# A change to a kernel

A Trainium2 kernel in Tile. Each change is traced through the code before it is run; then its result is given, and at the end why.

## The inputs

The reference program's inputs, by name, type and shape:

~~~text
x: float32 [64, 128, 128]
ctx_768: float32 [64, 77, 96]
L0_xattn_w_q: float32 [128, 1024]
L0_xattn_w_kv: float32 [96, 2048]
L0_xattn_w_out: float32 [1024, 128]
L0_xattn_b_out: float32 [128]
L0_ffn_router_w: float32 [8, 128]
L0_ffn_w1: float32 [8, 176, 128]
L0_ffn_w2: float32 [8, 128, 176]
L0_ffn_w3: float32 [8, 176, 128]
L0_ffn_sw1: float32 [176, 128]
L0_ffn_sw2: float32 [128, 176]
L0_ffn_sw3: float32 [176, 128]
~~~

## The kernel

This version passes the check below. Lines that stand in the diff are not repeated here, as marked.

~~~python
from contextlib import ExitStack
import concourse.bass as bass
import concourse.tile as tile
from concourse import mybir
# ... lines 5 to 10 stand in the diff
B, NQ, D = 64, 128, 128
NKV, DC = 77, 96
KP = 96
NH, HD = 16, 64
INNER = NH * HD
NT = NH * KP // 128
# ... lines 17 to 30 stand in the diff
def xattn_moe_kernel(
    ctx: ExitStack,
    tc: tile.TileContext,
    x: bass.AP,
    ctxT: bass.AP,
    wqT: bass.AP,
    wkT: bass.AP,
    wvT: bass.AP,
# ... lines 39 to 129 stand in the diff
            for k in range(4):
                h = 4 * q + k
                nc.tensor.matmul(pw[:, k * D : (k + 1) * D], left[:, h, :], right[:, h, :], start=True, stop=True)
            to = dst[:, 4 * q : 4 * q + 4, :].rearrange("p h d -> p (h d)")
            if q % 2 == 0:
# ... lines 135 to 203 stand in the diff
                    )
                dst = vo[:, i::3, :]
                src = pv.rearrange("p (m d) -> p m d", d=D)
                if i == 1:
# ... lines 208 to 371 stand in the diff
        "wqT": a["L0_xattn_w_q"].T,
        "wkT": a["L0_xattn_w_kv"][:, :INNER].T,
        "wvT": a["L0_xattn_w_kv"][:, INNER:].T,
# ... lines 375 to 385 stand in the diff
    import concourse.bacc as _bacc
    import concourse.tile as _tile
    from concourse.bass_utils import run_bass_kernel_spmd as _run
    nc = _bacc.Bacc("TRN2", target_bir_lowering=False, num_devices=1)
    arrays, args = {}, []
    for name, v in _laid_out(inputs).items():
        v = _np.ascontiguousarray(v)
        arrays[f"in_{name}_dram"] = v
        args.append(nc.dram_tensor(f"in_{name}_dram", v.shape, mybir.dt.from_np(v.dtype), kind="ExternalInput").ap())
    out = nc.dram_tensor("out_0_dram", (B, NQ, D), F32, kind="ExternalOutput").ap()
    with _tile.TileContext(nc) as tc:
        xattn_moe_kernel(tc, *args, out)
    r = _run(nc, [arrays], core_ids=[0])
    return r.results[0]["out_0_dram"]
~~~

## The check

Each version is built for the chip and then run in the instruction-level simulator with its race detector on. The run must end, and the outputs must be finite and agree with the reference within bounds. A version can fail by a data race, a semaphore race, a deadlock, NaN or inf, wrong values, a read of memory that it has not written, or a refusal by the build. The simulator fills memory that was never written with NaN and refuses most reads of bytes that still belong to an earlier tile. Tile gives a tile its slot at its first write; tiles of one tag take their slots in the order in which the code first writes them, while other ready work may be reordered; a deadlock over slots is found when the kernel is built.

## Change 1, to the kernel above

~~~diff
--- before.py
+++ after.py
@@ -5,6 +5,8 @@
 from concourse._compat import with_exitstack
 from concourse.masks import make_identity
 F32 = mybir.dt.float32
+BF16 = mybir.dt.bfloat16
+I32 = mybir.dt.int32
 AF = mybir.ActivationFunctionType
 ALU = mybir.AluOpType
 AX = mybir.AxisListType
@@ -17,14 +19,22 @@
 E, I = 8, 176
 IR = I - 128
 HI = 64 + IR
-NPAIR = E // 2
+W1, W3, WR, W2F, W2R, WALL = 0, 128, 256, 256 + HI, 384 + HI, 512 + HI
 G = 4
 NG = B // G
+SETS = (5, 5, 4, 2)
+QUAD = 4
+def n_quads(n):
+    return -(-(2 * n * G * NQ // 128 + E - 1) // QUAD)
 T = G * NQ
 TK = G * NKV
 EPS = 1e-5
 AHEAD = 2
 NAT = 4
+NHR = 2
+NX1 = 12
+DW = D + 2
+NOWHERE = 1e6
 LEAST = 2.0**-126
 SCALE = HD ** -0.5
 @with_exitstack
@@ -39,91 +49,90 @@
     w_out: bass.AP,
     b_out: bass.AP,
     rwT: bass.AP,
-    w13: bass.AP,
-    w2f: bass.AP,
-    w2r: bass.AP,
-    sw13: bass.AP,
-    sw2: bass.AP,
+    wx: bass.AP,
+    wsh: bass.AP,
     out: bass.AP,
 ):
     nc = tc.nc
     PSUM = bass.MemoryType.PSUM
     const = ctx.enter_context(tc.tile_pool(name="const", bufs=1))
     grp = ctx.enter_context(tc.tile_pool(name="grp", bufs=2))
-    bat = ctx.enter_context(tc.tile_pool(name="bat", bufs=2))
-    ffn = ctx.enter_context(tc.tile_pool(name="ffn", bufs=2))
+    dram = ctx.enter_context(tc.tile_pool(name="dram", bufs=1, space=bass.MemoryType.DRAM))
     small = ctx.enter_context(tc.tile_pool(name="small", bufs=3))
-    ps_s = ctx.enter_context(tc.tile_pool(name="ps_s", bufs=2, space=PSUM))
-    ps_g = ctx.enter_context(tc.tile_pool(name="ps_g", bufs=4, space=PSUM))
-    ident = const.tile([128, 128], F32, name="ident")
-    make_identity(nc, ident)
-    mhalf = const.tile([128, G], F32, name="mhalf")
-    nc.gpsimd.memset(mhalf, -0.5)
-    rank = const.tile([128, G, E], F32, name="rank")
-    for e in range(E):
-        nc.gpsimd.memset(rank[:, :, e : e + 1], float(E - e))
-    wqT_sb = const.tile([HD, NH, D], F32, name="wqT_sb")
-    wkT_sb = const.tile([HD, NH, DC], F32, name="wkT_sb")
-    wkq_sb = const.tile([DC, NH, D], F32, name="wkq_sb")
-    wvT_sb = const.tile([HD, NH, DC], F32, name="wvT_sb")
-    wvo_sb = const.tile([DC, NH, D], F32, name="wvo_sb")
-    wo_sb = const.tile([HD, NH, D], F32, name="wo_sb")
-    bo_sb = const.tile([128, D], F32, name="bo_sb")
-    rw_sb = const.tile([D, E], F32, name="rw_sb")
-    w13_sb = const.tile([D, NPAIR, 6, 128], F32, name="w13_sb")
-    w2f_sb = const.tile([128, E, D], F32, name="w2f_sb")
-    w2r_sb = const.tile([HI, NPAIR, 2 * D], F32, name="w2r_sb")
-    sw13_sb = const.tile([D, 2 * I], F32, name="sw13_sb")
-    sw2f_sb = const.tile([128, D], F32, name="sw2f_sb")
-    sw2r_sb = const.tile([IR, D], F32, name="sw2r_sb")
+    ps_s = ctx.enter_context(tc.tile_pool(name="ps_s", bufs=1, space=PSUM))
+    ps_g = ctx.enter_context(tc.tile_pool(name="ps_g", bufs=6, space=PSUM))
+    fold = tc.alloc_tile_pool(name="fold", bufs=1)
+    wqT_sb = fold.tile([HD, NH, D], F32, name="wqT_sb")
+    wkT_sb = fold.tile([HD, NH, DC], F32, name="wkT_sb")
+    wvT_sb = fold.tile([HD, NH, DC], F32, name="wvT_sb")
+    wo_sb = fold.tile([HD, NH, D], F32, name="wo_sb")
+    nc.sync.dma_start(out=wkT_sb, in_=wkT.rearrange("(h p) d -> p h d", p=HD))
+    nc.scalar.dma_start(out=wqT_sb, in_=wqT.rearrange("(h p) d -> p h d", p=HD))
     def load_inputs(g):
         xg = grp.tile([128, G, D], F32, tag="xg", name=f"xg_{g}", bufs=3)
         nc.sync.dma_start(out=xg, in_=x[g * G : (g + 1) * G].rearrange("b t d -> t b d"))
         cT = grp.tile([DC, G, KP], F32, tag="cT", name=f"cT_{g}", bufs=3)
         nc.sync.dma_start(out=cT, in_=ctxT[:, g * G : (g + 1) * G, :])
         return xg, cT
+    inputs = {0: load_inputs(0)}
+    nc.scalar.dma_start(out=wvT_sb, in_=wvT.rearrange("(h p) d -> p h d", p=HD))
+    nc.sync.dma_start(out=wo_sb, in_=w_out.rearrange("(h p) d -> p h d", p=HD))
+    bo_sb = const.tile([128, D], F32, name="bo_sb")
+    rw_sb = const.tile([D, E], F32, name="rw_sb")
+    wsh_sb = const.tile([128, WALL], F32, name="wsh_sb")
+    nc.scalar.dma_start(out=bo_sb, in_=b_out.rearrange("(o d) -> o d", o=1).broadcast_to([128, D]))
+    nc.sync.dma_start(out=rw_sb, in_=rwT)
+    nc.sync.dma_start(out=wsh_sb, in_=wsh)
+    ident = const.tile([128, 128], F32, name="ident")
+    make_identity(nc, ident)
+    mhalf = const.tile([128, G], F32, name="mhalf")
+    nc.gpsimd.memset(mhalf, -0.5)
     ats = []
     for i in range(NAT):
         a = const.tile([128, 8, KP], F32, name=f"at_{i}")
         nc.gpsimd.memset(a, 0.0)
         ats.append(a)
-    first = load_inputs(0)
-    nc.scalar.dma_start(out=wqT_sb, in_=wqT.rearrange("(h p) d -> p h d", p=HD))
-    nc.gpsimd.dma_start(out=wkT_sb, in_=wkT.rearrange("(h p) d -> p h d", p=HD))
-    nc.gpsimd.dma_start(out=wvT_sb, in_=wvT.rearrange("(h p) d -> p h d", p=HD))
-    nc.scalar.dma_start(out=wo_sb, in_=w_out.rearrange("(h p) d -> p h d", p=HD))
-    nc.scalar.dma_start(out=bo_sb, in_=b_out.rearrange("(o d) -> o d", o=1).broadcast_to([128, D]))
-    nc.gpsimd.dma_start(out=rw_sb, in_=rwT)
-    nc.gpsimd.dma_start(out=w13_sb, in_=w13)
-    nc.gpsimd.dma_start(out=w2f_sb, in_=w2f)
-    nc.gpsimd.dma_start(out=w2r_sb, in_=w2r)
-    nc.gpsimd.dma_start(out=sw13_sb, in_=sw13)
-    nc.gpsimd.dma_start(out=sw2f_sb, in_=sw2[:128])
-    nc.gpsimd.dma_start(out=sw2r_sb, in_=sw2[128:])
+    most = max(SETS)
+    rows = most * T + 128
+    nb = QUAD * n_quads(most)
+    rank = const.tile([128, G, E], F32, name="rank")
+    upto = const.tile([128, E, E], F32, name="upto")
+    first_row = const.tile([128, E], F32, name="first_row")
+    block_no = const.tile([128, nb], F32, name="block_no")
+    block_row = const.tile([128, nb], F32, name="block_row")
+    ones = const.tile([128, 128], BF16, name="ones")
+    before = const.tile([128, 128], BF16, name="before")
+    dest = const.tile([128, most, 2 * G], F32, name="dest")
+    spare = const.tile([128, nb], F32, name="spare")
+    hrs = [const.tile([128, T], F32, name=f"hr_{i}") for i in range(NHR)]
+    nobody = const.tile([128, DW], F32, name="nobody")
+    def iota(to, pattern, base, step):
+        nc.gpsimd.iota(to, pattern, base=base, channel_multiplier=step, allow_small_or_imprecise_dtypes=True)
+    def more_constants():
+        for e in range(E):
+            nc.gpsimd.memset(rank[:, :, e : e + 1], float(E - e))
+        nc.gpsimd.memset(upto, 0.0)
+        for e in range(E):
+            nc.gpsimd.memset(upto[:, e, : e + 1], 1.0)
+            nc.gpsimd.memset(first_row[:, e : e + 1], float(e * rows))
+        iota(block_no, [[1, nb]], 0, 0)
+        iota(block_row, [[128, nb]], 0, 0)
+        nc.gpsimd.memset(ones, 1.0)
+        nc.gpsimd.affine_select(before, ones, [[1, 128]], ALU.is_gt, 0.0, base=0, channel_multiplier=-1)
+        iota(dest.rearrange("p j k -> p (j k)"), [[128, most * 2 * G]], 0, 1)
+        iota(spare, [[128, nb]], most * 2 * T, 1)
+        for h in hrs:
+            nc.gpsimd.memset(h, 0.0)
+        nc.gpsimd.memset(nobody, 0.0)
+        nc.gpsimd.memset(nobody[:, D : D + 1], NOWHERE)
+        for to in sent:
+            nc.sync.dma_start(out=to[E * rows :, :], in_=nobody)
+    sent = [dram.tile([E * rows + 128, DW], F32, name=f"sent_{i}") for i in range(len(SETS))]
+    answers = [dram.tile([most * 2 * T + nb * 128, D], F32, name=f"answers_{i}") for i in range(len(SETS))]
+    wkq_sb = const.tile([DC, NH, D], F32, name="wkq_sb")
+    wvo_sb = const.tile([DC, NH, D], F32, name="wvo_sb")
     def bank(name, p=128):
         return ps_g.tile([128, 512], F32, tag="g", name=name)[:p]
-    def layernorm_T(src, tag, name):
-        st = small.tile([128, G, 6], F32, tag="st", name=f"st_{name}")
-        mv = small.tile([128, G, 2], F32, tag="mv", name=f"mv_{name}")
-        for b in range(G):
-            nc.vector.bn_stats(st[:, b, :], src[:, b, :])
-        for b in range(G):
-            nc.vector.bn_aggr(mv[:, b, :], st[:, b, :])
-        ve = small.tile([128, G], F32, tag="ve", name=f"ve_{name}")
-        nc.vector.tensor_scalar(ve, mv[:, :, 1], EPS, None, ALU.add)
-        rs = small.tile([128, G], F32, tag="rs", name=f"rs_{name}")
-        nc.gpsimd.tensor_tensor(rs, ve, mhalf, ALU.pow)
-        xn = grp.tile([128, G, D], F32, tag="xn", name=f"xn_{name}")
-        for b in range(G):
-            nc.vector.tensor_scalar(
-                xn[:, b, :], src[:, b, :], mv[:, b, 0:1], rs[:, b : b + 1], ALU.subtract, ALU.mult
-            )
-        pt = bank(f"pxT_{name}")
-        for b in range(G):
-            nc.tensor.transpose(pt[:, b * 128 : (b + 1) * 128], xn[:, b, :], ident)
-        xT = grp.tile([D, T], F32, tag=tag, name=f"{tag}_{name}")
-        nc.scalar.copy(xT, pt)
-        return xT
     def fold_weights(dst, left, right, name):
         for q in range(NH // 4):
             pw = bank(f"{name}_{q}", DC)
@@ -135,69 +144,106 @@
                 nc.scalar.copy(to, pw)
             else:
                 nc.vector.tensor_copy(to, pw)
-    def project(g, xg, cT):
-        xb = grp.tile([128, G, D], F32, tag="xb", name=f"xb_{g}")
-        nc.gpsimd.tensor_tensor(
-            xb, xg, bo_sb.rearrange("p (o d) -> p o d", o=1).broadcast_to([128, G, D]), ALU.add
-        )
-        kx = grp.tile([D, NH, TK], F32, tag="kx", name=f"kx_{g}")
-        xnT = None
-        for h in range(NH):
-            pk = bank(f"pk_{g}_{h}")
+    fold_weights(wkq_sb, wkT_sb, wqT_sb, "pwq")
+    fold_weights(wvo_sb, wvT_sb, wo_sb, "pwv")
+    fold.release()
+    bat = ctx.enter_context(tc.tile_pool(name="bat", bufs=2))
+    ffn = ctx.enter_context(tc.tile_pool(name="ffn", bufs=2))
+    per_set = ctx.enter_context(tc.tile_pool(name="per_set", bufs=2))
+    class Norm:
+        def __init__(self, name, src):
+            self.name, self.src = name, src
+        def stats(self):
+            st = small.tile([128, G, 6], F32, tag="st", name=f"st_{self.name}")
+            self.mv = small.tile([128, G, 2], F32, tag="mv", name=f"mv_{self.name}")
+            for b in range(G):
+                nc.vector.bn_stats(st[:, b, :], self.src[:, b, :])
+            for b in range(G):
+                nc.vector.bn_aggr(self.mv[:, b, :], st[:, b, :])
+            ve = small.tile([128, G], F32, tag="ve", name=f"ve_{self.name}")
+            nc.vector.tensor_scalar(ve, self.mv[:, :, 1], EPS, None, ALU.add)
+            self.rs = small.tile([128, G], F32, tag="rs", name=f"rs_{self.name}")
+            nc.gpsimd.tensor_tensor(self.rs, ve, mhalf, ALU.pow)
+        def scale(self, to):
+            self.to = to
+            for b in range(G):
+                nc.vector.tensor_scalar(
+                    to[:, b, :], self.src[:, b, :], self.mv[:, b, 0:1], self.rs[:, b : b + 1], ALU.subtract, ALU.mult
+                )
+        def transposed(self, tag):
+            pt = bank(f"pxT_{self.name}")
+            for b in range(G):
+                nc.tensor.transpose(pt[:, b * 128 : (b + 1) * 128], self.to[:, b, :], ident)
+            xT = grp.tile([D, T], F32, tag=tag, name=f"{tag}_{self.name}")
+            nc.scalar.copy(xT, pt)
+            return xT
+    def over_keys(a):
+        return a.rearrange("p r (j o) -> p r j o", o=1).broadcast_to([128, 2, 4, NKV])
+    class Attention:
+        def __init__(self, g):
+            self.g = g
+            self.xg, self.cT = inputs.pop(g)
+            self.norm = Norm(f"a{g}", self.xg)
+            self.kx = grp.tile([D, NH, TK], F32, tag="kx", name=f"kx_{g}")
+            self.vo, self.aT, self.at = {}, {}, {}
+        def normed(self):
+            xn = grp.tile([128, G, D], F32, tag="xn", name=f"xn_{self.g}", bufs=1)
+            self.norm.scale(xn)
+        def transpose(self):
+            self.xnT = self.norm.transposed("xnT")
+        def residual(self):
+            self.x1 = grp.tile([128, G, D], F32, tag="x1", name=f"x1_{self.g}", bufs=NX1)
+            nc.gpsimd.tensor_tensor(
+                self.x1, self.xg, bo_sb.rearrange("p (o d) -> p o d", o=1).broadcast_to([128, G, D]), ALU.add
+            )
+        def keys(self, h):
+            pk = bank(f"pk_{self.g}_{h}")
             nc.tensor.matmul(
                 pk[:, :TK].rearrange("p (b k) -> p b k", k=NKV),
                 wkq_sb[:, h, :],
-                cT[:, :, :NKV],
+                self.cT[:, :, :NKV],
                 start=True,
                 stop=True,
             )
-            if h % 2 == 0:
-                nc.scalar.copy(kx[:, h, :], pk[:, :TK])
-            else:
-                nc.vector.tensor_copy(kx[:, h, :], pk[:, :TK])
-            if h == 7:
-                xnT = layernorm_T(xg, "xnT", f"a{g}")
-        return xb, xnT, kx
-    def over_keys(a):
-        return a.rearrange("p r (j o) -> p r j o", o=1).broadcast_to([128, 2, 4, NKV])
-    def attention(g, cT, xb, xnT, kx):
-        x1 = grp.tile([128, G, D], F32, tag="x1", name=f"x1_{g}")
-        held = {}
-        def scores(b, t):
-            n = f"{g}_{b}_{t}"
+            nc.scalar.copy(self.kx[:, h, :], pk[:, :TK])
+        def scores(self, b, t):
+            n = f"{self.g}_{b}_{t}"
             ts, ks = slice(b * NQ, (b + 1) * NQ), slice(b * NKV, (b + 1) * NKV)
             ps = ps_s.tile([128, 2, 512], F32, tag="s", name=f"ps_{n}")
             for r in range(2):
                 h = 8 * t + 4 * r
                 nc.tensor.matmul(
                     ps[:, r, : 4 * NKV].rearrange("p (j k) -> p j k", k=NKV),
-                    xnT[:, ts],
-                    kx[:, h : h + 4, ks],
+                    self.xnT[:, ts],
+                    self.kx[:, h : h + 4, ks],
                     start=True,
                     stop=True,
                 )
             sc = ps[:, :, : 4 * NKV].rearrange("p r (j k) -> p r j k", k=NKV)
             mx = small.tile([128, 2, 4], F32, tag="mx", name=f"mx_{n}")
             nc.vector.tensor_reduce(mx, sc, AX.X, ALU.max)
-            full = ats[(2 * (g * G + b) + t) % NAT]
+            full = ats[(2 * (self.g * G + b) + t) % NAT]
             at = full.rearrange("p (r j) k -> p r j k", r=2)[:, :, :, :NKV]
             nc.vector.tensor_tensor(at, sc, over_keys(mx), ALU.subtract)
             nc.scalar.activation(at, at, AF.Exp, scale=SCALE)
+            self.at[b, t] = full
+        def weights(self, b, t):
+            n = f"{self.g}_{b}_{t}"
+            at = self.at[b, t].rearrange("p (r j) k -> p r j k", r=2)[:, :, :, :NKV]
             sm = small.tile([128, 2, 4], F32, tag="sm", name=f"sm_{n}")
             nc.vector.tensor_reduce(sm, at, AX.X, ALU.add)
             ri = small.tile([128, 2, 4], F32, tag="ri", name=f"ri_{n}")
             nc.vector.reciprocal(ri, sm)
             nc.gpsimd.tensor_tensor(at, at, over_keys(ri), ALU.mult)
-            return full
-        def values(b):
-            vo = bat.tile([128, NT, D], F32, tag="vo", name=f"vo_{g}_{b}", bufs=3)
+        def values(self, b):
+            self.vo[b] = vo = bat.tile([128, NT, D], F32, tag="vo", name=f"vo_{self.g}_{b}")
             for i in range(3):
-                pv = bank(f"pv_{g}_{b}_{i}")
+                pv = bank(f"pv_{self.g}_{b}_{i}")
                 for r in range(4):
                     h, k = divmod(4 * i + r, 3)
                     nc.tensor.matmul(
                         pv[r * 32 : (r + 1) * 32],
-                        cT[:, b, 32 * k : 32 * (k + 1)],
+                        self.cT[:, b, 32 * k : 32 * (k + 1)],
                         wvo_sb[:, h::4, :],
                         start=True,
                         stop=True,
@@ -208,164 +254,442 @@
                     nc.vector.tensor_copy(dst, src)
                 else:
                     nc.scalar.copy(dst, src)
-            aT = bat.tile([128, NT, NQ], F32, tag="aT", name=f"aT_{g}_{b}", bufs=3)
-            return vo, aT
-        def transposed(b, t, at):
-            n = f"{g}_{b}_{t}"
-            aT = held[b][1]
-            keys = at.rearrange("p h k -> p (h k)")
+        def transposes(self, b, t):
+            n = f"{self.g}_{b}_{t}"
+            if t == 0:
+                self.aT[b] = bat.tile([128, NT, NQ], F32, tag="aT", name=f"aT_{self.g}_{b}")
+            aT = self.aT[b]
+            keys = self.at.pop((b, t)).rearrange("p h k -> p (h k)")
             for i, m in enumerate((4, 2)):
                 pa = bank(f"pa_{n}_{i}")
                 for j in range(m):
                     c = 512 * i + 128 * j
                     nc.tensor.transpose(pa[:, j * NQ : (j + 1) * NQ], keys[:, c : c + 128], ident)
                 dst = aT[:, 6 * t + 4 * i : 6 * t + 4 * i + m, :].rearrange("p m q -> p (m q)")
-                if i == 0:
-                    nc.scalar.copy(dst, pa)
-                else:
-                    nc.vector.tensor_copy(dst, pa[:, : m * NQ])
-        def project_out(b):
-            vo, aT = held[b]
-            py = bank(f"py_{g}_{b}")
+                nc.scalar.copy(dst, pa[:, : m * NQ])
+        def out(self, b):
+            vo, aT = self.vo.pop(b), self.aT.pop(b)
+            py = bank(f"py_{self.g}_{b}")
             for m in range(NT):
                 nc.tensor.matmul(py[:, :D], aT[:, m, :], vo[:, m, :], start=(m == 0), stop=(m == NT - 1))
-            nc.vector.tensor_tensor(x1[:, b, :], py[:, :D], xb[:, b, :], ALU.add)
-        units = [(b, t) for b in range(G) for t in range(2)]
-        at = {}
-        for i in range(len(units) + AHEAD + 1):
-            if i < len(units):
-                b, t = units[i]
-                at[i] = scores(b, t)
-                if t == 0:
-                    held[b] = values(b)
-            k = i - AHEAD
-            if 0 <= k < len(units):
-                transposed(*units[k], at.pop(k))
-            k -= 1
-            if 0 <= k < len(units) and units[k][1] == 1:
-                project_out(units[k][0])
-        return x1
-    def gates(g, x2T):
-        shape = [128, G, E]
-        def wide(a):
-            return a.rearrange("p (b o) -> p b o", o=1).broadcast_to(shape)
-        def t3(tag):
-            return small.tile(shape, F32, tag=tag, name=f"{tag}_{g}", bufs=2)
-        def t2(tag):
-            return small.tile([128, G], F32, tag=tag, name=f"{tag}_{g}", bufs=2)
-        pl = bank(f"pl_{g}")
-        for b in range(G):
-            nc.tensor.matmul(
-                pl[:, b * E : (b + 1) * E], x2T[:, b * NQ : (b + 1) * NQ], rw_sb, start=True, stop=True
-            )
-        lg = t3("lg")
-        nc.vector.tensor_copy(lg.rearrange("p b e -> p (b e)"), pl[:, : G * E])
-        m = t2("gm")
-        nc.vector.tensor_reduce(m, lg, AX.X, ALU.max)
-        sc = t3("gsc")
-        nc.vector.tensor_tensor(sc, lg, wide(m), ALU.subtract)
-        nc.scalar.activation(sc, sc, AF.Exp)
-        s = t2("gs")
-        nc.vector.tensor_reduce(s, sc, AX.X, ALU.add)
-        ri = t2("gri")
-        nc.vector.reciprocal(ri, s)
-        nc.vector.tensor_tensor(sc, sc, wide(ri), ALU.mult)
-        nc.vector.scalar_tensor_tensor(sc, sc, LEAST, sc, ALU.is_ge, ALU.mult)
-        def first_max(src, k):
-            mk = t2(f"gm{k}")
+            nc.vector.tensor_tensor(self.x1[:, b, :], py[:, :D], self.x1[:, b, :], ALU.add)
+    def wide(a, shape):
+        return a.rearrange("p (b o) -> p b o", o=1).broadcast_to(shape)
+    def tops(a, shape):
+        return a.rearrange("p (o e) -> p o e", o=1).broadcast_to(shape)
+    class Set:
+        def __init__(self, i, start):
+            self.i, self.start, self.n = i, start, SETS[i]
+            self.quads = n_quads(self.n)
+            self.count = None
+            self.x1 = []
+            self.scatters = []
+            self.answered = []
+    hr_no = [0]
+    def gated(name, up):
+        p1 = bank(f"p1_{name}")
+        up(p1, W1, 128)
+        p3 = bank(f"p3_{name}")
+        up(p3, W3, 128)
+        a = ffn.tile([128, T], F32, tag="a", name=f"a_{name}")
+        nc.scalar.activation(a, p1, AF.Tanh, scale=0.5)
+        u = ffn.tile([128, T], F32, tag="u", name=f"u_{name}")
+        nc.vector.scalar_tensor_tensor(u, a, 1.0, p1, ALU.add, ALU.mult)
+        h = ffn.tile([128, T], F32, tag="h", name=f"h_{name}")
+        nc.vector.tensor_tensor(h, u, p3, ALU.mult)
+        return h
+    def gated_rest(name, up):
+        pr = bank(f"ph_{name}")
+        up(pr, WR, HI)
+        a = ffn.tile([128, T], F32, tag="a", name=f"ar_{name}")
+        nc.scalar.activation(a[:IR], pr[:IR], AF.Tanh, scale=0.5)
+        u = ffn.tile([128, T], F32, tag="u", name=f"ur_{name}")
+        nc.vector.scalar_tensor_tensor(u[64:HI], a[:IR], 1.0, pr[:IR], ALU.add, ALU.mult)
+        hr = hrs[hr_no[0] % NHR]
+        hr_no[0] += 1
+        nc.vector.tensor_tensor(hr[:IR], u[64:HI], pr[64:HI], ALU.mult)
+        return hr
+    class Router:
+        def __init__(self, g, st, x1):
+            self.g, self.st, self.x1 = g, st, x1
+            self.j = len(st.x1)
+            st.x1.append(x1)
+            self.norm = Norm(f"f{g}", x1)
+        def t3(self, tag):
+            return small.tile([128, G, E], F32, tag=tag, name=f"{tag}_{self.g}", bufs=1)
+        def t2(self, tag):
+            return small.tile([128, G], F32, tag=tag, name=f"{tag}_{self.g}", bufs=1)
+        def normed(self):
+            self.pay = grp.tile([128, 2, G, DW], F32, tag="pay", name=f"pay_{self.g}", bufs=1)
+            self.norm.scale(self.pay[:, 0, :, :D])
+        def transpose(self):
+            self.x2T = self.norm.transposed("x2T")
+            nc.scalar.copy(self.pay[:, 1, :, :D], self.pay[:, 0, :, :D])
+        def logits(self):
+            pl = bank(f"pl_{self.g}")
+            for b in range(G):
+                nc.tensor.matmul(
+                    pl[:, b * E : (b + 1) * E], self.x2T[:, b * NQ : (b + 1) * NQ], rw_sb, start=True, stop=True
+                )
+            self.lg = lg = self.t3("lg")
+            nc.vector.tensor_copy(lg.rearrange("p b e -> p (b e)"), pl[:, : G * E])
+            m = self.t2("gm")
+            nc.vector.tensor_reduce(m, lg, AX.X, ALU.max)
+            self.sc = sc = self.t3("gsc")
+            nc.vector.tensor_tensor(sc, lg, wide(m, sc.shape), ALU.subtract)
+            nc.scalar.activation(sc, sc, AF.Exp)
+        def first_max(self, src, k):
+            mk = self.t2(f"gm{k}")
             nc.vector.tensor_reduce(mk, src, AX.X, ALU.max)
-            eq = t3(f"geq{k}")
-            nc.vector.tensor_tensor(eq, src, wide(mk), ALU.is_equal)
+            eq = self.t3(f"geq{k}")
+            nc.vector.tensor_tensor(eq, src, wide(mk, src.shape), ALU.is_equal)
             nc.vector.tensor_tensor(eq, eq, rank, ALU.mult)
-            ik = t2(f"gi{k}")
+            ik = self.t2(f"gi{k}")
             nc.vector.tensor_reduce(ik, eq, AX.X, ALU.max)
-            nc.vector.tensor_tensor(eq, eq, wide(ik), ALU.is_equal)
-            return eq
-        one = first_max(sc, 1)
-        rest = t3("grest")
-        nc.vector.scalar_tensor_tensor(rest, one, -2.0, sc, ALU.mult, ALU.add)
-        two = first_max(rest, 2)
-        gate = t3("gate")
-        nc.vector.tensor_tensor(gate, one, two, ALU.add)
-        nc.vector.tensor_tensor(gate, gate, lg, ALU.mult)
-        return gate
-    def feed_forward(g, x1, x2T, gate):
-        def hidden(p):
-            shared = p == NPAIR
-            hs = []
-            for i in range(2 if shared else 3):
-                if shared:
-                    m = 128 if i == 0 else IR
-                    l1 = sw13_sb[:, i * 128 : i * 128 + m]
-                    l3 = sw13_sb[:, I + i * 128 : I + i * 128 + m]
+            nc.vector.tensor_tensor(self.oh[:, k], eq, wide(ik, src.shape), ALU.is_equal)
+        def choose(self):
+            sc = self.sc
+            s = self.t2("gs")
+            nc.vector.tensor_reduce(s, sc, AX.X, ALU.add)
+            ri = self.t2("gri")
+            nc.vector.reciprocal(ri, s)
+            nc.vector.tensor_tensor(sc, sc, wide(ri, sc.shape), ALU.mult)
+            nc.vector.scalar_tensor_tensor(sc, sc, LEAST, sc, ALU.is_ge, ALU.mult)
+            self.oh = small.tile([128, 2, G, E], F32, tag="oh", name=f"oh_{self.g}", bufs=1)
+            self.first_max(sc, 0)
+            rest = self.t3("grest")
+            nc.vector.scalar_tensor_tensor(rest, self.oh[:, 0], -2.0, sc, ALU.mult, ALU.add)
+            self.first_max(rest, 1)
+        def place(self):
+            st, g, j, oh = self.st, self.g, self.j, self.oh
+            sel = small.tile([128, G, E], BF16, tag="sel", name=f"sel_{g}", bufs=2)
+            nc.vector.tensor_tensor(sel, oh[:, 0], oh[:, 1], ALU.add)
+            pr = bank(f"pr_{g}")[:, : G * E]
+            nc.tensor.matmul(pr, before, sel.rearrange("p b e -> p (b e)"), start=True, stop=False)
+            if j:
+                nc.tensor.matmul(
+                    pr.rearrange("p (b e) -> p b e", e=E), ones, tops(st.count, [128, G, E]), start=False, stop=False
+                )
+            for k in range(1, G):
+                nc.tensor.matmul(
+                    pr[:, k * E :],
+                    ones,
+                    sel[:, : G - k, :].rearrange("p b e -> p (b e)"),
+                    start=False,
+                    stop=(k == G - 1),
+                )
+            at = self.t3("place")
+            nc.vector.tensor_tensor(
+                at, pr.rearrange("p (b e) -> p b e", e=E), tops(first_row, [128, G, E]), ALU.add
+            )
+            pos = small.tile([128, 2 * G], F32, tag="pos", name=f"pos_{g}", bufs=1)
+            for src, to, by in ((at, pos, 1.0), (self.lg, self.pay[:, :, :, D + 1].rearrange("p c b -> p c b"), 0.5)):
+                m = small.tile([128, 2, G, E], F32, tag="picked", name=f"picked_{g}", bufs=2)
+                for k in range(2):
+                    nc.vector.scalar_tensor_tensor(m[:, k], oh[:, k], by, src, ALU.mult, ALU.mult)
+                if to is pos:
+                    nc.vector.tensor_reduce(pos, m.rearrange("p c b e -> p (c b) e"), AX.X, ALU.add)
                 else:
-                    m = 128 if i < 2 else HI
-                    l1 = w13_sb[:, p, 2 * i, :m]
-                    l3 = w13_sb[:, p, 2 * i + 1, :m]
-                n = f"{g}_{p}_{i}"
-                p1 = bank(f"p1_{n}", m)
-                nc.tensor.matmul(p1, l1, x2T, start=True, stop=True)
-                p3 = bank(f"p3_{n}", m)
-                nc.tensor.matmul(p3, l3, x2T, start=True, stop=True)
-                a = ffn.tile([128, T], F32, tag="a", name=f"a_{n}", bufs=3)[:m]
-                nc.scalar.activation(a, p1, AF.Silu)
-                h = ffn.tile([128, T], F32, tag=f"h{i}", name=f"h_{n}")[:m]
-                nc.vector.tensor_tensor(h, a, p3, ALU.mult)
-                hs.append(h)
-            return hs
-        def combined(p, hs):
-            shared = p == NPAIR
+                    nc.vector.tensor_reduce(to, m, AX.X, ALU.add)
+            self.row = small.tile([128, 2 * G], I32, tag="row", name=f"row_{g}", bufs=2)
+            nc.vector.tensor_copy(self.row, pos)
+            nc.vector.tensor_copy(
+                self.pay[:, :, :, D], dest[:, j, :].rearrange("p (c b) -> p c b", c=2)
+            )
+            count = small.tile([128, E], BF16, tag="count", name=f"count_{g}", bufs=2)
+            part = small.tile([128, E], F32, tag="part", name=f"part_{g}", bufs=1)
+            nc.vector.tensor_reduce(part, sel.rearrange("p b e -> p e b"), AX.X, ALU.add)
+            if j:
+                nc.vector.tensor_tensor(count, part, st.count, ALU.add)
+            else:
+                nc.vector.tensor_copy(count, part)
+            st.count = count
+        def send(self, c, b):
+            st = self.st
+            i = c * G + b
+            ins = nc.gpsimd.indirect_dma_start(
+                out=sent[st.i],
+                out_offset=bass.IndirectOffsetOnAxis(ap=self.row[:, i : i + 1], axis=0),
+                in_=self.pay[:, c, b, :],
+                in_offset=None,
+            )
+            for other in st.scatters:
+                tc.declare_no_dep(ins.ins, other.ins, reason="rows of their own")
+            st.scatters.append(ins)
+        def up(self, to, c, m):
+            nc.tensor.matmul(to[:m], wsh_sb[:, c : c + m], self.x2T, start=True, stop=True)
+        def shared_up(self):
+            self.h = gated(f"s{self.g}", self.up)
+        def shared_rest(self):
+            self.hr = gated_rest(f"s{self.g}", self.up)
+        def shared_down(self):
+            py = bank(f"pf_{self.g}")
             for b in range(G):
                 ts = slice(b * NQ, (b + 1) * NQ)
-                py = bank(f"pf_{g}_{p}_{b}")
-                if shared:
-                    nc.tensor.matmul(py[:, :D], hs[0][:, ts], sw2f_sb, start=True, stop=False)
-                    nc.tensor.matmul(py[:, :D], hs[1][:, ts], sw2r_sb, start=False, stop=True)
-                    nc.vector.tensor_tensor(x1[:, b, :], py[:, :D], x1[:, b, :], ALU.add)
-                    continue
-                nc.tensor.matmul(py[:, : 2 * D], hs[2][:, ts], w2r_sb[:, p, :], start=True, stop=False)
-                for k in range(2):
-                    nc.tensor.matmul(
-                        py[:, k * D : (k + 1) * D], hs[k][:, ts], w2f_sb[:, 2 * p + k, :], start=False, stop=(k == 1)
+                nc.tensor.matmul(py[:, ts], self.h[:, ts], wsh_sb[:, W2F:W2R], start=True, stop=False)
+                nc.tensor.matmul(py[:, ts], self.hr[:, ts], wsh_sb[:, W2R:], start=False, stop=True)
+            x1f = self.x1.rearrange("p b d -> p (b d)")
+            nc.vector.scalar_tensor_tensor(x1f, py, 0.5, x1f, ALU.mult, ALU.add)
+    def tables(st):
+        n = st.i
+        nq = QUAD * st.quads
+        pc = bank(f"pc_{n}")[:, :E]
+        nc.tensor.matmul(pc, ones, st.count, start=True, stop=True)
+        def t(tag, *shape):
+            return small.tile([128, *shape], F32, tag=tag, name=f"{tag}_{n}", bufs=1)
+        cnt = t("cnt", E)
+        nc.vector.tensor_copy(cnt, pc)
+        end = small.tile([128, E], I32, tag="end", name=f"end_{n}", bufs=1)
+        nc.vector.tensor_tensor(end, cnt, first_row, ALU.add)
+        for e in range(E):
+            r0 = nc.sync.value_load(end[0:1, e : e + 1], min_val=0, max_val=E * rows - 128)
+            ins = nc.sync.dma_start(out=sent[n][bass.ds(r0, 128), :], in_=nobody)
+            for other in st.scatters:
+                tc.declare_no_dep(ins.ins, other.ins, reason="rows of their own")
+            st.scatters.append(ins)
+        nj = st.n * G
+        c1 = t("c1", E, nj)
+        nc.vector.tensor_tensor(c1, wide(cnt, c1.shape), tops(block_row[:, :nj], c1.shape), ALU.is_gt)
+        blocks = t("blocks", E)
+        nc.vector.tensor_reduce(blocks, c1, AX.X, ALU.add)
+        c2 = t("c2", E, E)
+        nc.vector.tensor_tensor(c2, upto, tops(blocks, c2.shape), ALU.mult)
+        last = t("last", E)
+        nc.vector.tensor_reduce(last, c2, AX.X, ALU.add)
+        c3 = t("c3", nq, E)
+        nc.vector.tensor_tensor(c3, wide(block_no[:, :nq], c3.shape), tops(last, c3.shape), ALU.is_ge)
+        ex = t("ex", nq)
+        nc.vector.tensor_reduce(ex, c3, AX.X, ALU.add)
+        nc.vector.tensor_tensor(c3, c3, tops(blocks, c3.shape), ALU.mult)
+        done = t("done", nq)
+        nc.vector.tensor_reduce(done, c3, AX.X, ALU.add)
+        r = t("r", nq)
+        nc.vector.scalar_tensor_tensor(r, done, -128.0, block_row[:, :nq], ALU.mult, ALU.add)
+        nc.vector.scalar_tensor_tensor(r, ex, float(rows), r, ALU.mult, ALU.add)
+        st.from_row = per_set.tile([128, nq], I32, tag="from_row", name=f"from_row_{n}")
+        nc.vector.tensor_scalar(st.from_row, r, float(E * rows), None, ALU.min)
+        st.w_row = per_set.tile([128, nq], I32, tag="w_row", name=f"w_row_{n}")
+        nc.vector.tensor_scalar(st.w_row, ex, float(E - 1), 128.0, ALU.min, ALU.mult)
+    class Quad:
+        def __init__(self, st, q):
+            self.st, self.q, self.name = st, q, f"{st.i}_{q}"
+        def load(self):
+            st = self.st
+            self.w = []
+            self.xb = ffn.tile([128, QUAD, DW], F32, tag="xb", name=f"xb_{self.name}")
+            for j in range(QUAD):
+                k = QUAD * self.q + j
+                w = ffn.tile([128, WALL], F32, tag="w", name=f"w_{self.name}_{j}", bufs=2 * QUAD)
+                fr = nc.sync.value_load(st.from_row[0:1, k : k + 1], min_val=0, max_val=E * rows)
+                ins = nc.sync.dma_start(out=self.xb[:, j, :], in_=sent[st.i][bass.ds(fr, 128), :])
+                for other in st.scatters:
+                    tc.add_manual_dep(
+                        ins.ins,
+                        other.ins.name,
+                        mybir.DependencyInfo(mybir.DependencyClass.Sync, mybir.DependencyReason.DATA),
+                        reason="rows of this block",
                     )
-                for k in range(2):
-                    e = 2 * p + k
-                    nc.vector.scalar_tensor_tensor(
-                        x1[:, b, :], py[:, k * D : (k + 1) * D], gate[:, b, e : e + 1], x1[:, b, :], ALU.mult, ALU.add
-                    )
-        hs = hidden(0)
-        for p in range(NPAIR + 1):
-            ahead = hidden(p + 1) if p < NPAIR else None
-            combined(p, hs)
-            hs = ahead
-        nc.sync.dma_start(out=out[g * G : (g + 1) * G].rearrange("b t d -> t b d"), in_=x1)
-    fold_weights(wkq_sb, wkT_sb, wqT_sb, "pwq")
-    fold_weights(wvo_sb, wvT_sb, wo_sb, "pwv")
-    cT = first[1]
-    projected = project(0, *first)
+                wr = nc.sync.value_load(st.w_row[0:1, k : k + 1], min_val=0, max_val=(E - 1) * 128)
+                nc.sync.dma_start(out=w, in_=wx[bass.ds(wr, 128), :])
+                self.w.append(w)
+        def transpose(self):
+            pt = bank(f"pt_{self.name}")
+            for j in range(QUAD):
+                nc.tensor.transpose(pt[:, j * 128 : (j + 1) * 128], self.xb[:, j, :D], ident)
+            self.xT = ffn.tile([D, T], F32, tag="xT", name=f"xT_{self.name}")
+            nc.scalar.copy(self.xT, pt)
+            self.to = small.tile([128, QUAD], I32, tag="to", name=f"to_{self.name}")
+            nc.vector.tensor_tensor(
+                self.to, self.xb[:, :, D], spare[:, QUAD * self.q : QUAD * (self.q + 1)], ALU.min
+            )
+        def up(self, to, c, m):
+            for j in range(QUAD):
+                ts = slice(j * 128, (j + 1) * 128)
+                nc.tensor.matmul(to[:m, ts], self.w[j][:, c : c + m], self.xT[:, ts], start=True, stop=True)
+        def first(self):
+            self.h = gated(self.name, self.up)
+        def rest(self):
+            self.hr = gated_rest(self.name, self.up)
+        def down(self):
+            py = bank(f"pq_{self.name}")
+            for j in range(QUAD):
+                ts = slice(j * 128, (j + 1) * 128)
+                nc.tensor.matmul(py[:, ts], self.h[:, ts], self.w[j][:, W2F:W2R], start=True, stop=False)
+                nc.tensor.matmul(py[:, ts], self.hr[:, ts], self.w[j][:, W2R:], start=False, stop=True)
+            self.y = ffn.tile([128, QUAD, D], F32, tag="y", name=f"y_{self.name}")
+            for j in range(QUAD):
+                nc.scalar.mul(self.y[:, j, :], py[:, j * 128 : (j + 1) * 128], self.xb[:, j, D + 1 : D + 2])
+        def answer(self, j):
+            st = self.st
+            ins = nc.gpsimd.indirect_dma_start(
+                out=answers[st.i],
+                out_offset=bass.IndirectOffsetOnAxis(ap=self.to[:, j : j + 1], axis=0),
+                in_=self.y[:, j, :],
+                in_offset=None,
+            )
+            for other in st.answered:
+                tc.declare_no_dep(ins.ins, other.ins, reason="rows of their own")
+            st.answered.append(ins)
+    class Combine:
+        def __init__(self, st, j):
+            self.st, self.j = st, j
+        def load(self):
+            st, j = self.st, self.j
+            self.ya = ffn.tile([128, 2 * G, D], F32, tag="ya", name=f"ya_{st.i}_{j}")
+            nc.sync.dma_start(
+                out=self.ya,
+                in_=answers[st.i][j * 2 * T : (j + 1) * 2 * T, :].rearrange("(k p) d -> p k d", p=128),
+            )
+        def add(self):
+            st, j = self.st, self.j
+            g, x1 = st.start + j, st.x1[j]
+            for c in range(2):
+                nc.vector.tensor_tensor(x1, x1, self.ya[:, c * G : (c + 1) * G, :], ALU.add)
+            nc.sync.dma_start(out=out[g * G : (g + 1) * G].rearrange("b t d -> t b d"), in_=x1)
+    units = [(g, b, t) for g in range(NG) for b in range(G) for t in range(2)]
+    plan = {}
+    def at(when, *steps):
+        plan.setdefault(when, []).extend(steps)
+    atts = {}
+    routers = {}
+    sets = []
+    def attention_of(g):
+        if g not in atts:
+            atts[g] = Attention(g)
+        return atts[g]
+    def prepare(g, k):
+        a = attention_of(g)
+        if k < 8:
+            a.keys(2 * k)
+            a.keys(2 * k + 1)
+        elif k == 8:
+            a.norm.stats()
+            a.residual()
+        elif k == 9:
+            a.normed()
+        elif k == 10:
+            a.transpose()
+    def load_group(g):
+        inputs[g] = load_inputs(g)
     for g in range(NG):
-        loaded = load_inputs(g + 1) if g + 1 < NG else None
-        x1 = attention(g, cT, *projected)
-        if loaded is not None:
-            cT = loaded[1]
-            projected = project(g + 1, *loaded)
-        x2T = layernorm_T(x1, "x2T", f"f{g}")
-        gate = gates(g, x2T)
-        feed_forward(g, x1, x2T, gate)
+        p = 16 * g
+        if g + 1 < NG:
+            if g + 2 < NG:
+                at(p + 3, lambda g=g: load_group(g + 2))
+            for k, when in enumerate((0, 1, 2, 4, 5, 6, 8, 9)):
+                at(p + when, lambda g=g, k=k: prepare(g + 1, k))
+            at(p + 3, lambda g=g: prepare(g + 1, 8))
+            at(p + 5, lambda g=g: prepare(g + 1, 9))
+            at(p + 7, lambda g=g: prepare(g + 1, 10))
+    def route(g, step):
+        if g not in routers:
+            st = next(s for s in sets if s.start <= g < s.start + s.n)
+            routers[g] = Router(g, st, atts[g].x1)
+        getattr(routers[g], step)()
+    g = 0
+    for i, n in enumerate(SETS):
+        sets.append(Set(i, g))
+        g += n
+    for st in sets:
+        for g in range(st.start, st.start + st.n):
+            p = 16 * (g + 1)
+            at(p + 1, lambda g=g: route(g, "_stats"))
+            at(p + 2, lambda g=g: route(g, "normed"))
+            at(p + 3, lambda g=g: route(g, "transpose"))
+            at(p + 4, lambda g=g: route(g, "logits"))
+            at(p + 5, lambda g=g: route(g, "choose"))
+            at(p + 7, lambda g=g: route(g, "place"))
+            at(p + 10, lambda g=g: route(g, "shared_up"))
+            at(p + 11, lambda g=g: route(g, "shared_rest"))
+            at(p + 12, lambda g=g: route(g, "shared_down"))
+            for k in range(4):
+                for c in range(2):
+                    at(p + 8 + k, lambda g=g, c=c, b=k: routers[g].send(c, b))
+        st.ready = 16 * (st.start + st.n) + 13
+        at(st.ready - 5, lambda st=st: tables(st))
+    end = 16 * NG
+    for st, after in zip(sets, sets[1:] + [None]):
+        until = after.ready if after else None
+        for q in range(st.quads):
+            quad = Quad(st, q)
+            if until:
+                p = st.ready + 2 + (until - 6 - st.ready) * q // st.quads
+            else:
+                p = st.ready + 1 + 3 * q
+            at(p - 3, quad.load)
+            at(p, quad.transpose)
+            at(p + 1, quad.first)
+            at(p + 2, quad.rest)
+            at(p + 3, quad.down)
+            for j in range(QUAD):
+                at(p + 3 + j // 2, lambda quad=quad, j=j: quad.answer(j))
+        for j in range(st.n):
+            c = Combine(st, j)
+            at(p + 6 + 2 * j, c.load)
+            at(p + 8 + 2 * j, c.add)
+    Router._stats = lambda self: self.norm.stats()
+    def run(when):
+        for step in plan.pop(when, ()):
+            step()
+    def unit(k):
+        g, b, t = units[k]
+        return attention_of(g), b, t
+    for k in (0, 1, 2, 3, 8, 4, 5, 9, 6, 7, 10):
+        prepare(0, k)
+    if NG > 1:
+        load_group(1)
+    for k in range(AHEAD):
+        a, b, t = unit(k)
+        a.scores(b, t)
+        a.weights(b, t)
+        if k == 0:
+            more_constants()
+    for k in range(len(units) + 1):
+        ahead = k + AHEAD < len(units)
+        if ahead:
+            a, b, t = unit(k + AHEAD)
+            a.scores(b, t)
+        if k and k % 2 == 0:
+            a, b, t = unit(k - 1)
+            a.out(b)
+        if k == len(units):
+            break
+        run(2 * k)
+        a, b, t = unit(k)
+        a.transposes(b, t)
+        if t == 1:
+            a.values(b)
+        if ahead:
+            a, b, t = unit(k + AHEAD)
+            a.weights(b, t)
+        run(2 * k + 1)
+    while plan:
+        run(min(plan))
+    last = {}
+    for ins in list(nc.cur_bb.bb.instructions):
+        before_it = last.get(ins.engine)
+        if before_it is not None:
+            tc.add_manual_dep(
+                ins,
+                before_it.name,
+                mybir.DependencyInfo(mybir.DependencyClass.NoSync, mybir.DependencyReason.DATA),
+                reason="program order",
+            )
+        last[ins.engine] = ins
 def _laid_out(inputs):
     import numpy as np
     a = {k: np.asarray(v) for k, v in inputs.items()}
     f = np.float32
-    w1, w3 = (a[f"L0_ffn_{n}"].transpose(2, 0, 1) for n in ("w1", "w3"))
-    w13 = np.zeros((D, NPAIR, 6, 128), f)
-    for k, w in enumerate((w1, w3)):
-        for r in range(2):
-            w13[:, :, 2 * r + k, :] = w[:, r::2, :128]
-            w13[:, :, 4 + k, 64 * r : 64 * r + IR] = w[:, r::2, 128:]
-    w2 = a["L0_ffn_w2"].transpose(2, 0, 1)
-    w2r = np.zeros((HI, NPAIR, 2 * D), f)
-    for r in range(2):
-        w2r[64 * r : 64 * r + IR, :, r * D : (r + 1) * D] = w2[128:, r::2, :]
+    def packed(w1, w3, w2):
+        w = np.zeros((128, WALL), f)
+        w[:, W1:W3] = w1[:128].T
+        w[:, W3:WR] = w3[:128].T
+        w[:, WR : WR + IR] = w1[128:].T
+        w[:, WR + 64 : W2F] = w3[128:].T
+        w[:, W2F:W2R] = w2[:, :128].T
+        w[:IR, W2R:] = w2[:, 128:].T
+        return w
+    w1, w2, w3 = (a[f"L0_ffn_w{n}"] for n in (1, 2, 3))
     return {
         "x": a["x"],
         "ctxT": np.pad(a["ctx_768"].transpose(2, 0, 1), ((0, 0), (0, 0), (0, KP - NKV))),
@@ -375,11 +699,8 @@
         "w_out": a["L0_xattn_w_out"],
         "b_out": a["L0_xattn_b_out"],
         "rwT": a["L0_ffn_router_w"].T,
-        "w13": w13,
-        "w2f": w2[:128],
-        "w2r": w2r,
-        "sw13": np.concatenate([a["L0_ffn_sw1"].T, a["L0_ffn_sw3"].T], axis=1),
-        "sw2": a["L0_ffn_sw2"].T,
+        "wx": np.concatenate([packed(w1[e], w3[e], w2[e]) for e in range(E)]),
+        "wsh": packed(a["L0_ffn_sw1"], a["L0_ffn_sw3"], a["L0_ffn_sw2"]),
     }
 def kernel(**inputs):
     import numpy as _np
~~~

### Trace

1. Hunks in order.
- Constants: `SETS`, `n_quads`, `W1..WALL`, `NX1`, `DW`, `NHR`.
- Pools: `ps_s` bufs=1, `ps_g` bufs=6, DRAM pool, `fold` pool released before `bat`, `ffn`, `per_set`.
- New constants, DRAM tiles `sent` and `answers`.
- Attention becomes a class stepped by `plan`; `vo`, `aT` bufs=2, `xn` bufs=1, `x1` bufs=12.
- Routing now scatters rows per expert; `tables` computes block tables; `Quad` runs four blocks of 128 rows; `Combine` gathers.
- NoSync edges fix program order per engine.
- `_laid_out` packs `wx`, `wsh`.

2. PSUM. `ps_s` holds [128,2,512] F32, two banks, once; `ps_g` six banks. The total is 8, which fits.

3. SBUF, bytes per partition, rounded up to 32.
- const: ident 512, mhalf 32, bo 512, rw 32, wsh 2496, ats 12288, rank 128, upto 256, first_row 32, block_no, block_row and spare 576, ones and before 512, dest 160, hrs 4096, nobody 544, wkq and wvo 16384: 38560.
- grp: xg 6144, cT 4608, kx 39424, xn 2048, x1 24576, xnT 4096, x2T 4096, pay 4160: 89152.
- small: norms and softmax 864, six `t3` 768, seven `t2` 224, oh 256, sel 128, pos 32, picked 512, row 64, count 64, part 32, tables 3136, to 96: 6176.
- bat 24576. ffn: a, u, h 12288, xb 4160, w 19968, xT 4096, y 4096, ya 8192: 52800. per_set 768.
- Sum 212032. The Trainium skill's SBUF page gives about 208 KiB usable. It fits by about 800 bytes. `fold` takes 28672 where 78144 come later.

4. Packed layout. IR=48, HI=112, W2F=368, W2R=496, WALL=624. `W2R:` has 128 columns. `hr` is zero above row 48 from `memset(h, 0.0)` and only `hr[:IR]` is written; `wx` rows above 48 are zero too. `u[64:HI]` is written from `a[:IR]` (SBUF) and `pr[:IR]` (PSUM), then multiplied with `pr[64:HI]`. Each instruction has one PSUM tensor input, as the PSUM rule demands. Tanh form: (tanh(x/2)+1)·x·p3 is twice silu·p3; 0.5 comes back in `shared_down` and in the picked logits. Values agree.

5. Row placement. `before` keeps 1 where i-p > 0, so the product counts lower tokens. k=1..3 add `sel[:, :G-k]` at `pr[:, k*E:]`, so batch 3 gets batches 2, 1, 0. `first_row` = 2688e. The first matmul covers all 32 columns with start=True, so later ones accumulate. Per-partition counts reach at most 20, exact in BF16; sums are in F32 PSUM, and `part` is F32 before its copy.

6. Do blocks read unwritten DRAM? An expert holds at most 2560 rows; `nobody` fills 128 rows from `end`, ending at most at 2688(e+1). The last block overruns by at most 127 rows, all written. For finished experts ex=8 and r >= 21504, clipped to `E*rows`, where `more_constants` wrote 128 rows. Blocks for n=5: at most 40+7=47, against 48 in 12 quads. `value_load` bounds hold: 7·2688+2560 = 21376 = `E*rows - 128`.

7. Answers. `dest` = 128(8j+k)+p, matching `j * 2 * T`. Padding rows carry 1e6, clipped to `spare`, unique for each block and partition, below 5120+6144. Every token's two rows are written, so `ya` reads written rows. The payload of padding rows is zero.

8. Order of scatters and block loads. Set 0: last group p=80; place 87, sends 88..91, `tables` at 88 after the two sends appended earlier; first load at 92. Last set: p=256, sends to 267, first load 270-3=267, appended after the sends. So every scatter is in `st.scatters` when `load` adds its manual Sync edges. `place` precedes `tables`, so the counts are complete.

9. Slots under forced order. x1_12 is first written at 16·11+3=179; group 0's add is at 170 (quad 11 p=162, add p+8). Groups 13..15 need adds at 172..176, against 195 and later. w and xb, set 2: p = 239, 241, 244, 246, 249, 252... Quad 2 loads at 241 and needs quad 0's `down` at 242. Is that a cycle? The sync queue waits on TensorE, whose work up to 242 needs xb loaded by 238 and no later sync transfer. It only stalls. Tail spacing 3: quad 2 loads at 273, after quad 0's `down` in that step's list. h: at 250 shared_up and quad 4 hold both slots, both freed at 252 before quad 5 at 253. hr: two rests at 251, both consumed at 252. `pay` lives p+2..p+11, next at p+18. ya load j follows add j-2. kx_{g+1} starts at 16g, after the last scores of g-1. No cycle.

10. Attention order. Unit 8g+8's scores run at time 16g+12; keys end at 16g+9, xnT is at 16g+7. ats index: scores k+2 overwrites k-2, already transposed. vo is written at odd k and read by `out` at the top of k+1. The router starts at 16(g+1)+1, after `out` of batch 3 at k=8(g+1).

11. Unordered accesses. Scatters to `sent` are mutually disjoint: exact positions, and `nobody` rows lie past the final count. The initial sentinel write precedes the first scatter, and loads wait on that scatter.

12. `Combine.load` reads `answers[st.i][j * 2 * T ...]`, with no manual edges to `st.answered`, unlike `Quad.load`. Could only the last scatter be waited for? The scatters are declared independent among themselves, and per the DMA page completion is not ordered across transfers. What is declared is only writer-writer independence; the read itself is an ordinary tracked tile access, overlapping all whole-tile writers. If the access history keeps only the newest writer, the other scatters of quads 10 and 11 would have no wait of their own here: earlier ones are covered by reuse of the y slots. The Trainium skill does not say how that history treats declared-independent writers. The code printed shows no certain loss, but this stays open as the main risk.

13. Operands. GpSimd touches SBUF only (residual from xg and bo, pow, softmax scale). Casts to I32 or BF16 are done by VectorE into SBUF. Indirect DMA is on GpSimd and plain DMA on sync and scalar. Both operands of the bf16 matmuls are bf16.

14. Weighing. Arithmetic, layout, slots and space hold; the space margin is narrow. The riskiest new access is the `ya` gather after mutually independent scatters; what likely closes it is the tracked read `in_=answers[st.i][...]` following every `answer` in trace order (p+6 against p+4). A pass is expected, with a data race there as the chief alternative.

Verdict before the run: it passes the check (chance of passing: 66 in 100).

### Result

The version passed the check. It also gave the right result on a Trainium2 chip.

## Why change 1 passed

A near version deadlocked:

~~~text
DeadlockException: Deadlock detected!
Tile x1_11_7457 (needed by I-7458, InstTensorTensor from kernel.py::196) is waiting for a slot of tag 'x1' of pool 'grp' (bufs=11); all of that tag's slots are held by x1_0_227, x1_10_6511, x1_1_433, x1_2_845, x1_3_1378, x1_4_1912, x1_5_2446, x1_6_2980, x1_7_3847, x1_8_4703, x1_9_5650.
If the tiles on a line above must be live at the same time, raise bufs= for their tag or give some of them another tag.
  line 710, in kernel: with _tile.TileContext(nc) as tc:
~~~

From that version to this one:

~~~diff
--- before.py
+++ after.py
@@ -33,5 +33,5 @@
 NAT = 4
 NHR = 2
-NX1 = 11
+NX1 = 12
 DW = D + 2
 NOWHERE = 1e6
@@ -482,5 +482,12 @@
                 w = ffn.tile([128, WALL], F32, tag="w", name=f"w_{self.name}_{j}", bufs=2 * QUAD)
                 fr = nc.sync.value_load(st.from_row[0:1, k : k + 1], min_val=0, max_val=E * rows)
-                nc.sync.dma_start(out=self.xb[:, j, :], in_=sent[st.i][bass.ds(fr, 128), :])
+                ins = nc.sync.dma_start(out=self.xb[:, j, :], in_=sent[st.i][bass.ds(fr, 128), :])
+                for other in st.scatters:
+                    tc.add_manual_dep(
+                        ins.ins,
+                        other.ins.name,
+                        mybir.DependencyInfo(mybir.DependencyClass.Sync, mybir.DependencyReason.DATA),
+                        reason="rows of this block",
+                    )
                 wr = nc.sync.value_load(st.w_row[0:1, k : k + 1], min_val=0, max_val=(E - 1) * 128)
                 nc.sync.dma_start(out=w, in_=wx[bass.ds(wr, 128), :])
~~~

The easiest place to break is the `x1` ring. `residual` first writes `x1_g` on Pool at plan step 16(g-1)+3, and the slot is freed only after `Combine.add` reads it and its store to `out` ends. Set 0 has 12 quads. Quad 11 sits at 95 + 74·11//12 = 162, its `answer` scatters (Pool) at 165 and 166, and group 0's `add` at 170.

With `NX1 = 11`, `x1_11` is written at 163 and needs the slot of `x1_0`. The closing loop's `reason="program order"` edges keep Pool's quad 11 scatters behind that write. The add needs those scatters, so the cycle closes. The message names this pair of tiles: `x1_11_7457` waits in an `InstTensorTensor`, and all 11 slots are held by `x1_0` to `x1_10`. That the blocked Pool scatters are the return path is read from the code, since the message does not name them.

`NX1 = 12` moves the first reuse to `x1_12` at 179, after 170. `x1_13` to `x1_15` are written at 195, 211 and 227, against adds at 172, 174 and 176. The deciding rule comes from the message and the code: nothing that the release of a slot needs may stand, in the forced order, behind the write that waits for that slot.

The near version also lacked the Sync edges in `Quad.load`. The build stopped before a program existed, so whether their absence races is not run.

The trace in hindsight. Step 9 decided it: it sets the first write of `x1_12` at 179 against the add at 170, and one slot fewer would have put `x1_11` at 163. Step 3's sum recounts to 212032, about 800 bytes below the limit of about 212,800, and the build accepted it. Step 12 left open how the access history treats writers declared independent, and weighed the case of a history that keeps only the newest. The pass settles that the race detector found no such race in this version, and the chip run gave the right result. Neither shows how the history works. The build also settles step 9's "It only stalls" for the quad loads: no slot deadlock was found.

To carry over. When a software-pipelined schedule is pinned by program-order edges, compute for each long-lived tag the step of the first write that reuses a slot and the step of the old tile's last reader. Check too that no queue needed by that reader stands behind the write.
